# A change to a kernel

A Trainium2 kernel in Tile for eight cores. Each change is traced through the code before it is run; then its result is given, and at the end why.

## The inputs

From the reference program:

~~~python
kernel_name = 'mk_xattn_ffn_d1_seqx_r4_490dae'
~~~

The reference program's inputs, by name, type and shape, before any split over the cores:

~~~text
x: bfloat16 [2, 1024, 256]
ctx_1024: bfloat16 [2, 77, 256]
L0_xattn_W_attn: bfloat16 [256, 768]
L0_xattn_b_attn: bfloat16 [768]
L0_xattn_W_proj: bfloat16 [256, 256]
L0_xattn_b_proj: bfloat16 [256]
L0_ffn_W_fc: bfloat16 [1024, 256]
L0_ffn_ln_w: bfloat16 [1024]
L0_ffn_ln_b: bfloat16 [1024]
L0_ffn_W_proj: bfloat16 [256, 1024]
~~~

## The kernel

This version passes the check below.

~~~python
from contextlib import ExitStack
from concourse import bass, mybir
BF = mybir.dt.bfloat16
F32 = mybir.dt.float32
I32 = mybir.dt.int32
AL = mybir.AluOpType
AF = mybir.ActivationFunctionType
AX = mybir.AxisListType
EXT = 80
NK = 9
NEG = -1e30
UNITS = [[[0, 1], [2, 3, 4]], [[0, 1], [2, 3], [4, 5], [6, 7, 8]]]
def input_shard_spec():
    return {"x": ("core_a", None, None), "ctx_1024": ("core_a", None, None)}
def kernel(tc, ins, outs):
    nc = tc.nc
    with ExitStack() as es:
        Kern(tc, nc, ins, outs[0], es).run()
class Kern:
    def __init__(self, tc, nc, ins, out, es):
        self.tc, self.nc, self.ins, self.out = tc, nc, ins, out
        self.cp = es.enter_context(tc.sbuf_pool(name="const", bufs=1))
        self.wk = es.enter_context(tc.sbuf_pool(name="work", bufs=3))
        self.pp = es.enter_context(tc.sbuf_pool(name="pt", bufs=4))
        self.ps_s = es.enter_context(tc.psum_pool(name="ps_s", bufs=2))
        self.ps_a = es.enter_context(tc.psum_pool(name="ps_a", bufs=2))
        self.ps_m = es.enter_context(tc.psum_pool(name="ps_m", bufs=2))
    def ct(self, shape, dt, name):
        return self.cp.tile(shape, dt, name=name)
    def pm(self):
        return self.ps_m.tile([128, 512], F32, name="pm")
    def loads(self):
        nc, ins, ct = self.nc, self.ins, self.ct
        x, ctx, b_attn = ins["x"], ins["ctx_1024"], ins["L0_xattn_b_attn"]
        w_proj = ins["L0_xattn_W_proj"]
        self.xt = ct([128, 8, 256], BF, "xt")
        xv = x[0].rearrange("(t p) d -> p t d", p=128)
        def xl(eng, t2):
            eng.dma_start(out=self.xt[:, 2 * t2:2 * t2 + 2, :], in_=xv[:, 2 * t2:2 * t2 + 2, :])
        self.wa = ct([128, 2, 768], BF, "wa")
        self.brow = ct([4, 128], BF, "brow")
        self.ctxs = ct([77, 256], BF, "ctxs")
        self.bvv = ct([128, 3, 256], BF, "bvv")
        self.wTf = ct([128, 2, 1024], BF, "wTf")
        self.wTo = ct([128, 8, 256], BF, "wTo")
        self.wp = ct([128, 4, 256], BF, "wp")
        self.lnr = ct([16, 128], BF, "lnr")
        self.ones_f = ct([1, 2], F32, "ones_f")
        nc.vector.memset(self.ones_f[:], 0.0)
        xl(nc.sync, 0)
        nc.scalar.dma_start(out=self.brow[:], in_=b_attn[0:512].rearrange("(t p) -> t p", p=128))
        xl(nc.sync, 1)
        nc.scalar.dma_start(out=self.ctxs[:], in_=ctx[0])
        nc.sync.dma_start(out=self.wa[:], in_=ins["L0_xattn_W_attn"].rearrange("(k p) c -> p k c", p=128))
        xl(nc.scalar, 2)
        nc.sync.dma_start(out=self.bvv[:], in_=b_attn[512:768].rearrange("(o q c) -> o q c", o=1, q=1).broadcast_to([128, 3, 256]))
        xl(nc.scalar, 3)
        dmy = ct([1, 2], F32, "dmy")
        nc.scalar.activation(out=dmy[:], in_=self.ones_f[:], func=AF.Exp)
        nc.sync.dma_start_transpose(out=self.wTf[:], in_=ins["L0_ffn_W_fc"][:, :])
        nc.sync.dma_start_transpose(out=self.wTo[:], in_=ins["L0_ffn_W_proj"][:, :])
        nc.sync.dma_start(out=self.lnr[0:8, :], in_=ins["L0_ffn_ln_w"].rearrange("(t p) -> t p", p=128))
        nc.sync.dma_start(out=self.lnr[8:16, :], in_=ins["L0_ffn_ln_b"].rearrange("(t p) -> t p", p=128))
        nc.vector.memset(self.wp[:].rearrange("p a b -> p (a b)").bitcast(F32), 0.0)
        wpv = w_proj.rearrange("(g h r) d -> h r g d", g=4, h=4, r=16)
        for h in range(4):
            nc.sync.dma_start(out=self.wp[32 * h:32 * h + 16, :, :], in_=wpv[h])
        nc.sync.dma_start(out=self.wp[16:17, 0, :], in_=ins["L0_xattn_b_proj"].rearrange("(o c) -> o c", o=1))
    def consts(self):
        nc, ct = self.nc, self.ct
        IS = self.IS = ct([128, 160], BF, "IS")
        self.ident = IS[:, 0:128]
        V = self.V = ct([128, NK, 16, 32], BF, "V")
        self.Vi = V[:].rearrange("p k h c -> p (k h c)").bitcast(I32)
        pidx = ct([128, 1], I32, "pidx")
        nc.gpsimd.iota(pidx[:], pattern=[[0, 1]], base=0, channel_multiplier=1)
        nc.gpsimd.memset(IS[:, 0:128], 1.0)
        nc.gpsimd.affine_select(out=IS[:, 0:128], in_=IS[:, 0:128], pattern=[[1, 128]], compare_op=AL.is_equal, fill=0.0, base=0, channel_multiplier=-1)
        xi = ct([128, 211], F32, "xi")
        nc.gpsimd.iota(xi[:], pattern=[[1, 211]], base=-84, channel_multiplier=0, allow_small_or_imprecise_dtypes=True)
        ii = ct([128, 2, 32], F32, "ii")
        nc.gpsimd.iota(ii[:], pattern=[[0, 2], [1, 32]], base=0, channel_multiplier=0, allow_small_or_imprecise_dtypes=True)
        self.mhalf = ct([128, 2], F32, "mhalf")
        nc.gpsimd.memset(self.mhalf[:], -0.5)
        rowm = self.rowm = ct([128, 2], F32, "rowm")
        nc.gpsimd.memset(rowm[:], 1.0)
        nc.gpsimd.affine_select(out=rowm[:, 0:1], in_=rowm[:, 0:1], pattern=[[0, 1]], compare_op=AL.is_ge, fill=0.0, base=-80, channel_multiplier=1)
        nc.gpsimd.affine_select(out=rowm[:, 1:2], in_=rowm[:, 1:2], pattern=[[0, 1]], compare_op=AL.is_ge, fill=0.0, base=76, channel_multiplier=-1)
        self.onec0 = ct([128, 1], F32, "onec0")
        nc.gpsimd.tensor_tensor(out=self.onec0[:], in0=rowm[:, 0:1], in1=rowm[:, 1:2], op=AL.add)
        j = self.j = nc.gpsimd.partition_id() % 4
        nc.gpsimd.tensor_copy(out=IS[:, 128:160], in_=IS[:, 0:128].rearrange("p (g u) -> p g u", u=4)[:, :, bass.ds(j, 1)])
        nc.gpsimd.memset(self.Vi[:, 0:512], 0x3F803F80)
        self.xnT = ct([128, 2, 1152], BF, "xnT")
        self.KT = ct([128, 2, 1152], BF, "KT")
        nc.vector.memset(self.xnT[:, :, 0:EXT], 0.0)
        nc.vector.memset(self.xnT[:, :, 1104:1152], 0.0)
        nc.vector.memset(self.KT[:, :, 64:EXT], 0.0)
        nc.vector.memset(self.KT[:, :, 1104:1152], 0.0)
        nc.vector.memset(self.KT[:, :, 592:640], 0.0)
        nc.vector.memset(self.xnT[:, :, 592:640], 0.0)
        self.ones = ct([128, 32], BF, "ones")
        nc.vector.memset(self.ones[:], 1.0)
        c32i = ct([128, 2], I32, "c32i")
        nc.vector.tensor_single_scalar(c32i[:, 0:1], pidx[:], 31, op=AL.bitwise_and)
        nc.vector.tensor_scalar(out=c32i[:, 1:2], in0=pidx[:], scalar1=4, scalar2=1, op0=AL.logical_shift_right, op1=AL.bitwise_and)
        cf = ct([128, 4], F32, "cf")
        nc.vector.tensor_scalar(out=cf[:, 0:1], in0=c32i[:, 0:1], scalar1=4.0, scalar2=None, op0=AL.mult)
        nc.vector.tensor_copy(out=cf[:, 1:2], in_=c32i[:, 0:1])
        nc.vector.tensor_copy(out=cf[:, 3:4], in_=c32i[:, 1:2])
        nc.vector.tensor_scalar(out=cf[:, 2:3], in0=cf[:, 3:4], scalar1=-1.0, scalar2=1.0, op0=AL.mult, op1=AL.add)
        self.pmk = ct([128, 2, 128], BF, "pmk")
        nc.vector.tensor_copy(out=self.pmk[:], in_=cf[:, 2:4].unsqueeze(2).broadcast_to([128, 2, 128]))
        lx = ct([128, 211], F32, "lx")
        nc.vector.tensor_scalar(out=lx[:], in0=xi[:], scalar1=cf[:, 0:1], scalar2=None, op0=AL.subtract)
        la = ct([128, 211], F32, "la")
        nc.vector.tensor_single_scalar(la[:], lx[:], 0.0, op=AL.is_ge)
        self.lext = ct([128, 211], BF, "lext")
        nc.vector.scalar_tensor_tensor(out=self.lext[:], in0=lx[:], scalar=3.0, in1=la[:], op0=AL.is_le, op1=AL.mult)
        self.R = ct([128, 2, 32], BF, "R")
        nc.vector.tensor_scalar(out=self.R[:], in0=ii[:], scalar1=cf[:, 1:2], scalar2=NEG, op0=AL.is_le, op1=AL.mult)
        self.LL = ct([128, 208], BF, "LL")
    def consts2(self):
        nc, ct = self.nc, self.ct
        nc.gpsimd.tensor_copy(out=self.LL[:], in_=self.lext[:, bass.ds(3 - self.j, 208)])
        nc.gpsimd.tensor_copy(out=self.V[:, 0, :, 16:32], in_=self.onec0[:].unsqueeze(1).broadcast_to([128, 16, 16]))
        nc.gpsimd.memset(self.Vi[:, 512:1280], 0x3F803F80)
    def consts3(self):
        nc = self.nc
        nc.vector.tensor_scalar(out=self.bvv[:, 0, :], in0=self.bvv[:, 0, :], scalar1=self.rowm[:, 0:1], scalar2=None, op0=AL.mult)
    def ln_stats(self, tp):
        nc = self.nc
        st = self.wk.tile([128, 2, 6], F32, name="st")
        mv = self.wk.tile([128, 2, 2], F32, name="mv")
        for q in range(2):
            nc.vector.bn_stats(out=st[:, q, :], in_=self.xt[:, 2 * tp + q, :])
        for q in range(2):
            nc.vector.bn_aggr(out=mv[:, q, :], in_=st[:, q, :])
        ve = self.wk.tile([128, 2], F32, name="ve")
        nc.vector.tensor_scalar_add(ve[:], mv[:, :, 1], 1e-5)
        rs = self.wk.tile([128, 2], F32, name="rs")
        nc.gpsimd.tensor_tensor(out=rs[:], in0=ve[:], in1=self.mhalf[:], op=AL.pow)
        self.lnd[tp] = (mv, rs)
    def ln_apply(self, tp):
        nc = self.nc
        mv, rs = self.lnd[tp]
        for q in range(2):
            t = 2 * tp + q
            xn = self.wk.tile([128, 256], BF, name="xn")
            nc.vector.tensor_scalar(out=xn[:], in0=self.xt[:, t, :], scalar1=mv[:, q, 0:1], scalar2=rs[:, q:q + 1], op0=AL.subtract, op1=AL.mult)
            pt = self.pm()
            for hf in range(2):
                nc.tensor.matmul(pt[:, 160 * hf:160 * hf + 160], lhsT=xn[:, 128 * hf:128 * hf + 128], rhs=self.IS[:], start=True, stop=True)
            ptv = pt[:, 0:320].rearrange("p (h c) -> p h c", h=2)
            nc.scalar.copy(out=self.xnT[:, :, EXT + 128 * t:EXT + 128 * t + 128], in_=ptv[:, :, 0:128])
            nc.scalar.copy(out=self.xqT[:, :, 32 * t:32 * t + 32], in_=ptv[:, :, 128:160])
    def k_proj(self, n, hf, eng="act"):
        nc = self.nc
        pk = self.pm()
        for kd in range(2):
            nc.tensor.matmul(pk[:], lhsT=self.wa[:, kd, 256 + 128 * hf:384 + 128 * hf], rhs=self.xnT[:, kd, EXT + 512 * n:EXT + 512 * n + 512], start=(kd == 0), stop=(kd == 1))
        o = self.KT[:, hf, EXT + 512 * n:EXT + 512 * n + 512]
        if eng == "act":
            nc.scalar.activation(out=o, in_=pk[:], func=AF.Identity, bias=self.bcol[:, 2 + hf:3 + hf])
        else:
            nc.vector.tensor_scalar(out=o, in0=pk[:], scalar1=self.bcol[:, 2 + hf:3 + hf], scalar2=None, op0=AL.add)
    def q_proj(self, n):
        nc = self.nc
        pq = self.pm()
        for hf in range(2):
            for kd in range(2):
                nc.tensor.matmul(pq[:, 128 * hf:128 * hf + 128], lhsT=self.wa[:, kd, 128 * hf:128 * hf + 128], rhs=self.xqT[:, kd, 128 * n:128 * n + 128], start=(kd == 0), stop=(kd == 1))
        for hf in range(2):
            nc.vector.scalar_tensor_tensor(out=self.QT[:, hf, :, 128 * n:128 * n + 128], in0=pq[:, 128 * hf:128 * hf + 128].unsqueeze(1).broadcast_to([128, 2, 128]),
                                           scalar=self.bcol[:, hf:hf + 1], in1=self.pmk[:], op0=AL.add, op1=AL.mult)
    def v_proj(self, ks):
        nc = self.nc
        pv = self.pm()
        for q, k in enumerate(ks):
            o = pv[:, 256 * q:256 * q + 256]
            for kd in range(2):
                nc.tensor.matmul(o, lhsT=self.xnT[:, kd, 128 * k:128 * k + 128], rhs=self.wa[:, kd, 512:768], start=(kd == 0), stop=(kd == 1 and k != 0), skip_group_check=True)
            if k == 0:
                nc.tensor.matmul(o, lhsT=self.IS[0:77, 0:128], rhs=self.ctxs[:], start=False, stop=True, skip_group_check=True)
        n = len(ks)
        b0 = 0 if ks[0] == 0 else 1
        nc.vector.tensor_tensor(out=self.V[:, ks[0]:ks[0] + n, :, 0:16], in0=pv[:, 0:256 * n].rearrange("p (t h c) -> p t h c", t=n, h=16),
                                in1=self.bvv[:, b0:b0 + n, :].rearrange("p t (h c) -> p t h c", h=16), op=AL.add)
    def kwin(self, s, k):
        lo, hi = 128 * s, 128 * s + 128
        i0 = 0 if k == 0 else 32 * k - 20
        return max(lo, i0), hi, i0
    def s_unit(self, s, g, ui):
        nc = self.nc
        u = UNITS[s][ui]
        hf = g // 2
        wins = [self.kwin(s, k) for k in u]
        offs, o = [], 0
        for a, b, _ in wins:
            offs.append(o)
            o += 2 * (b - a)
        sps = self.ps_s.tile([128, 2, 512], F32, name="sps")
        for q, k in enumerate(u):
            a, b, i0 = wins[q]
            n = b - a
            ml, mh = max(a, i0), min(b, i0 + 32)
            for pi in range(2):
                r = (2 * g + pi) % 4
                rs_ = slice(32 * r, 32 * r + 32)
                ov = sps[:, pi, offs[q]:offs[q] + 2 * n].rearrange("p (h c) -> p h c", h=2)
                nc.tensor.matmul(ov, lhsT=self.KT[rs_, hf, 128 * k:128 * k + 128], rhs=self.QT[rs_, hf, :, a:b], start=(q == 0), stop=False, skip_group_check=True)
            if mh > ml:
                for pi in range(2):
                    r = (2 * g + pi) % 4
                    rs_ = slice(32 * r, 32 * r + 32)
                    ov = sps[:, pi, offs[q]:offs[q] + 2 * n].rearrange("p (h c) -> p h c", h=2)
                    LLs = self.LL[rs_, 0:128] if k == 0 else self.LL[rs_, 80:208]
                    nc.tensor.matmul(ov[:, :, ml - a:mh - a], lhsT=LLs, rhs=self.R[rs_, :, ml - i0:mh - i0], start=False, stop=False, skip_group_check=True)
        self.su[(s, g, ui)] = (sps, wins, offs, o)
    def exp_unit(self, s, g, ui):
        sps, wins, offs, o = self.su[(s, g, ui)]
        P = self.pp.tile([128, 2, 512], BF, name="P")
        self.nc.scalar.activation(out=P[:, :, 0:o], in_=sps[:, :, 0:o], func=AF.Exp, scale=0.25)
        self.pu[(s, g, ui)] = P
    def pv_unit(self, s, g, ui):
        nc = self.nc
        _, wins, offs, o = self.su[(s, g, ui)]
        P = self.pu[(s, g, ui)]
        u = UNITS[s][ui]
        kl = NK if s else 5
        if ui == 0:
            self.acc[(s, g)] = self.ps_a.tile([128, 512], F32, name="acc")
        acc = self.acc[(s, g)]
        for q, k in enumerate(u):
            a, b, i0 = wins[q]
            n = b - a
            for h in range(4):
                pi, par = h // 2, h % 2
                pv = P[:, pi, offs[q] + par * n:offs[q] + par * n + n]
                nc.tensor.matmul(acc[32 * h:32 * h + 32, a - 128 * s:b - 128 * s], lhsT=self.V[:, k, 4 * g + h, :], rhs=pv, start=(k == 0), stop=(k == kl - 1), skip_group_check=True, tile_position=(0, 32 * h))
    def norm(self, s, g):
        nc = self.nc
        acc = self.acc[(s, g)]
        yq = self.wk.tile([128, 4, 32], F32, name="yq")
        nc.vector.transpose(out=yq[:].rearrange("p b c -> p (b c)"), in_=acc[:, 0:128])
        rec = self.wk.tile([128, 4], F32, name="rec")
        nc.vector.reciprocal(out=rec[:], in_=yq[:, :, 16])
        yn = self.wk.tile([128, 4, 32], BF, name="yn")
        nc.vector.tensor_tensor(out=yn[:], in0=yq[:], in1=rec[:].unsqueeze(2).broadcast_to([128, 4, 32]), op=AL.mult)
        nc.vector.transpose(out=self.yT[:, s, g, :], in_=yn[:].rearrange("p b c -> p (b c)"))
    def wq_gamma(self, w, wid):
        nc = self.nc
        wf = w[:].rearrange("p a b -> p (a b)")
        ab = self.ct([128, 2048], BF, "wabs%d" % wid)
        nc.vector.tensor_single_scalar(ab[:].bitcast(I32), wf.bitcast(I32), 0x7FFF7FFF, op=AL.bitwise_and)
        pg = self.pm()
        for c in range(4):
            nc.tensor.matmul(pg[32 * c:32 * c + 32, :], lhsT=self.ones[:], rhs=ab[:, 512 * c:512 * c + 512], start=True, stop=True, tile_position=(0, 32 * c))
        gs = self.ct([128, 1], F32, "gs%d" % wid)
        nc.vector.tensor_reduce(out=gs[:], in_=pg[:], axis=AX.X, op=AL.add)
        return gs
    def wq_thr(self, gs, wid):
        nc = self.nc
        p2 = self.pm()
        nc.tensor.matmul(p2[:, 0:1], lhsT=self.q32[:], rhs=gs[:], start=True, stop=True)
        th = self.ct([128, 2], F32, "th%d" % wid)
        nc.vector.tensor_scalar(out=th[:, 0:1], in0=p2[:, 0:1], scalar1=1.0 / (1024 * 256), scalar2=1e-6, op0=AL.mult, op1=AL.add)
        nc.vector.tensor_single_scalar(th[:, 1:2], th[:, 0:1], -0.5, op=AL.mult)
        nc.vector.tensor_single_scalar(th[:, 0:1], th[:, 0:1], 0.5, op=AL.mult)
        return th
    def wq_tern(self, w, th, wid, out):
        nc = self.nc
        wf = w[:].rearrange("p a b -> p (a b)")
        qa = self.ct([128, 2048], BF, "qa%d" % wid)
        qb = self.ct([128, 2048], BF, "qb%d" % wid)
        nc.vector.tensor_scalar(out=qa[:], in0=wf, scalar1=th[:, 0:1], scalar2=None, op0=AL.is_gt)
        nc.vector.tensor_scalar(out=qb[:], in0=wf, scalar1=th[:, 1:2], scalar2=None, op0=AL.is_lt)
        nc.gpsimd.tensor_tensor(out=out[:].rearrange("p a b -> p (a b)"), in0=qa[:], in1=qb[:], op=AL.subtract)
    def wconst(self):
        nc, ct = self.nc, self.ct
        self.q32 = ct([128, 128], F32, "q32")
        nc.gpsimd.memset(self.q32[:], 1.0 / 32.0)
    def lnw_cols(self):
        nc = self.nc
        pl = self.pm()
        nc.tensor.matmul(pl[:, 0:16], lhsT=self.lnr[:], rhs=self.IS[0:16, 0:16], start=True, stop=True)
        self.lwb = self.ct([128, 16], F32, "lwb")
        nc.vector.tensor_copy(out=self.lwb[:], in_=pl[:, 0:16])
        self.lbr = self.ct([128, 8, 32], BF, "lbr")
        nc.vector.tensor_copy(out=self.lbr[:], in_=self.lwb[:, 8:16].unsqueeze(2).broadcast_to([128, 8, 32]))
    def wpr_scale(self):
        nc = self.nc
        for ht in range(8):
            nc.vector.tensor_scalar(out=self.wpr[:, ht, 0:256], in0=self.wqT[:, ht, :], scalar1=self.lwb[:, ht:ht + 1], scalar2=None, op0=AL.mult)
    def wcol(self):
        nc = self.nc
        pc = self.pm()
        for r in range(2):
            for c in range(4):
                ht = 4 * r + c
                nc.tensor.matmul(pc[32 * c:32 * c + 32, 0:256], lhsT=self.ones[:], rhs=self.wpr[:, ht, 0:256], start=(r == 0), stop=(r == 1), tile_position=(0, 32 * c), skip_group_check=True)
        pb = self.pm()
        for r in range(2):
            for c in range(4):
                ht = 4 * r + c
                nc.tensor.matmul(pb[32 * c:32 * c + 32, 0:256], lhsT=self.lbr[:, ht, :], rhs=self.wqT[:, ht, :], start=(r == 0), stop=(r == 1), tile_position=(0, 32 * c), skip_group_check=True)
        cs = self.ct([128, 512], F32, "cs")
        nc.vector.tensor_copy(out=cs[:, 0:256], in_=pc[:, 0:256])
        nc.vector.tensor_copy(out=cs[:, 256:512], in_=pb[:, 0:256])
        self.cs = cs
    def wcol2(self):
        nc = self.nc
        p2 = self.pm()
        nc.tensor.matmul(p2[:], lhsT=self.q32[:], rhs=self.cs[:], start=True, stop=True)
        self.cneg = self.ct([128, 256], F32, "cneg")
        nc.vector.tensor_scalar(out=self.cneg[:], in0=p2[:, 0:256], scalar1=-1.0, scalar2=None, op0=AL.mult)
        self.bW = self.ct([128, 256], F32, "bW")
        nc.vector.tensor_copy(out=self.bW[:], in_=p2[:, 256:512])
    def post_a(self, s):
        nc = self.nc
        px = self.ps_a.tile([128, 512], F32, name="acc")
        self.px = getattr(self, "px", {})
        self.px[s] = px
        nc.tensor.matmul(px[:, 0:256], lhsT=self.ident, rhs=self.xown[:, s, :], start=True, stop=False, skip_group_check=True)
        for g in range(4):
            nc.tensor.matmul(px[:, 0:256], lhsT=self.yT[:, s, g, :], rhs=self.wp[:, g, :], start=False, stop=(g == 3), skip_group_check=True)
        st = self.wk.tile([128, 6], F32, name="st1")
        nc.vector.bn_stats(out=st[:], in_=px[:, 0:256])
        mv = self.wk.tile([128, 2], F32, name="mv1")
        nc.vector.bn_aggr(out=mv[:], in_=st[:])
        ve = self.wk.tile([128, 1], F32, name="ve1")
        nc.vector.tensor_scalar_add(ve[:], mv[:, 1:2], 1e-5)
        rs = self.wk.tile([128, 1], F32, name="rs1")
        nc.gpsimd.tensor_tensor(out=rs[:], in0=ve[:], in1=self.mhalf[:, 0:1], op=AL.pow)
        self.pa[s] = (mv, rs)
    def post_b(self, s, act):
        nc = self.nc
        px = self.px[s]
        mv, rs = self.pa[s]
        xn = self.wk.tile([128, 256], BF, name="xn1")
        nc.vector.tensor_scalar(out=xn[:], in0=px[:, 0:256], scalar1=mv[:, 0:1], scalar2=rs[:], op0=AL.subtract, op1=AL.mult)
        pt = px
        for hf in range(2):
            nc.tensor.matmul(pt[:, 256 + 128 * hf:384 + 128 * hf], lhsT=xn[:, 128 * hf:128 * hf + 128], rhs=self.ident, start=True, stop=True, skip_group_check=True)
        x2T = self.wk.tile([128, 2, 128], BF, name="x2T")
        (nc.scalar.copy if act else nc.vector.tensor_copy)(out=x2T[:, 0, :], in_=pt[:, 256:384])
        nc.vector.tensor_copy(out=x2T[:, 1, :], in_=pt[:, 384:512])
        xb = self.ct([128, 256], F32, "xb%d" % s)
        nc.vector.tensor_tensor(out=xb[:], in0=px[:, 0:256], in1=self.bW[:], op=AL.add)
        self.pb_[s] = (x2T, xb)
    def post_c(self, s):
        nc = self.nc
        x2T, xb = self.pb_[s]
        ph = [self.pm(), self.pm()]
        for hb in range(2):
            for q in range(4):
                ht = hb * 4 + q
                for kd in range(2):
                    nc.tensor.matmul(ph[hb][:, 128 * q:128 * q + 128], lhsT=self.wqf[:, kd, 128 * ht:128 * ht + 128], rhs=x2T[:, kd, :], start=(kd == 0), stop=(kd == 1))
        self.ph[s] = ph
    def post_d(self, s):
        nc = self.nc
        gT = self.ct([128, 8, 128], BF, "gT%d" % s)
        for hb in range(2):
            nc.scalar.activation(out=gT[:, 4 * hb:4 * hb + 4, :], in_=self.ph[s][hb][:].rearrange("p (a b) -> p a b", a=4), func=AF.Gelu)
        self.gT[s] = gT
    def post_e(self, s, dst):
        nc = self.nc
        gT = self.gT[s]
        x2T, xb = self.pb_[s]
        pp = self.ps_s.tile([128, 2, 512], F32, name="sps")
        po, pg = pp[:, 0, :], pp[:, 1, :]
        for ht in range(8):
            nc.tensor.matmul(po[:, 0:257], lhsT=gT[:, ht, :], rhs=self.wpr[:, ht, 0:257], start=(ht == 0), stop=(ht == 7))
            nc.tensor.matmul(pg[:, 0:128], lhsT=gT[:, ht, :], rhs=gT[:, ht, :], start=(ht == 0), stop=(ht == 7))
        mu = self.wk.tile([128, 4], F32, name="mu")
        junk = self.wk.tile([128, 128], F32, name="junk")
        nc.vector.tensor_scalar(out=mu[:, 0:1], in0=po[:, 256:257], scalar1=1.0 / 1024, scalar2=None, op0=AL.mult)
        nc.vector.tensor_tensor(out=mu[:, 2:3], in0=mu[:, 0:1], in1=mu[:, 0:1], op=AL.mult)
        nc.vector.scalar_tensor_tensor(out=junk[:], in0=pg[:, 0:128], scalar=1.0 / 1024, in1=self.ident, op0=AL.mult, op1=AL.mult, accum_out=mu[:, 1:2])
        nc.vector.tensor_scalar(out=mu[:, 3:4], in0=mu[:, 1:2], scalar1=mu[:, 2:3], scalar2=1e-5, op0=AL.subtract, op1=AL.add)
        rs2 = self.wk.tile([128, 1], F32, name="rs2")
        nc.gpsimd.tensor_tensor(out=rs2[:], in0=mu[:, 3:4], in1=self.mhalf[:, 0:1], op=AL.pow)
        t1 = self.wk.tile([128, 256], F32, name="t1")
        nc.vector.scalar_tensor_tensor(out=t1[:], in0=self.cneg[:], scalar=mu[:, 0:1], in1=po[:, 0:256], op0=AL.mult, op1=AL.add)
        nc.vector.scalar_tensor_tensor(out=dst, in0=t1[:], scalar=rs2[:], in1=xb[:], op0=AL.mult, op1=AL.add)
    def run(self):
        tc, nc, ct = self.tc, self.nc, self.ct
        self.lnd, self.su, self.pu = {}, {}, {}
        self.pa, self.pb_, self.ph, self.gT = {}, {}, {}, {}
        outt = [ct([128, 256], BF, "outt%d" % s) for s in range(2)]
        recv = [ct([128, 8, 256], BF, "recv%d" % s) for s in range(2)]
        self.yT = ct([128, 2, 4, 128], BF, "yT")
        self.xqT = ct([128, 2, 256], BF, "xqT")
        self.QT = ct([128, 2, 2, 256], BF, "QT")
        self.bcol = ct([128, 4], F32, "bcol")
        self.wqf = ct([128, 2, 1024], BF, "wqf")
        self.wqT = ct([128, 8, 256], BF, "wqT")
        self.wpr = ct([128, 8, 258], BF, "wpr")
        self.acc = {}
        self.xown = ct([128, 2, 256], BF, "xown")
        x = self.ins["x"]
        with tc.manual_schedule():
            self.loads()
            self.consts()
            self.ln_stats(0)
            self.ln_stats(1)
            pb = self.pm()
            nc.tensor.matmul(pb[:, 0:4], lhsT=self.brow[:], rhs=self.IS[0:4, 0:4], start=True, stop=True)
            nc.scalar.copy(out=self.bcol[:], in_=pb[:, 0:4])
            pc = self.pm()
            for hf in range(2):
                nc.tensor.matmul(pc[:, 77 * hf:77 * hf + 77], lhsT=self.ctxs[:, 128 * hf:128 * hf + 128], rhs=self.IS[0:77, 0:77], start=True, stop=True)
            nc.scalar.copy(out=self.KT[:, :, 0:77], in_=pc[:, 0:154].rearrange("p (h c) -> p h c", h=2))
            self.ln_apply(0)
            self.ln_stats(2)
            self.ln_apply(1)
            self.consts2()
            self.ln_stats(3)
            self.q_proj(0)
            self.k_proj(0, 0)
            self.consts3()
            self.s_unit(0, 0, 0)
            self.exp_unit(0, 0, 0)
            self.v_proj([0, 1])
            self.s_unit(0, 0, 1)
            self.exp_unit(0, 0, 1)
            self.v_proj([2, 3])
            nc.gpsimd.memset(self.Vi[:, 1280:2304], 0x3F803F80)
            self.pv_unit(0, 0, 0)
            self.v_proj([4])
            self.k_proj(0, 1, "dve")
            nc.gpsimd.dma_start(out=self.xown[:], in_=x[0].rearrange("(s p u) d -> p s u d", s=2, u=4)[:, :, bass.ds(self.j, 1), :])
            self.wconst()
            units = [(0, g, u) for g in range(4) for u in range(2)] + [(1, g, u) for g in range(4) for u in range(4)]
            fill = {}
            def at(i, f, *a):
                fill.setdefault(i, []).append((f, a))
            at(0, self.ln_apply, 2)
            at(1, self.ln_apply, 3)
            at(2, self.q_proj, 1)
            at(2, self.k_proj, 1, 0)
            at(3, self.v_proj, [5, 6])
            at(4, self.v_proj, [7, 8])
            at(5, self.k_proj, 1, 1, "dve")
            at(7, self.v_proj, [4])
            st = {}
            at(7, lambda: st.update(g0=self.wq_gamma(self.wTo, 0)))
            at(8, lambda: st.update(t0=self.wq_thr(st["g0"], 0)))
            at(8, self.lnw_cols)
            at(9, lambda: self.wq_tern(self.wTo, st["t0"], 0, self.wqT))
            at(10, lambda: st.update(g1=self.wq_gamma(self.wTf, 1)))
            at(11, lambda: st.update(t1=self.wq_thr(st["g1"], 1)))
            at(11, lambda: self.wq_tern(self.wTf, st["t1"], 1, self.wqf))
            at(12, self.wpr_scale)
            at(13, self.wcol)
            at(14, self.wcol2)
            at(14, lambda: nc.gpsimd.memset(self.wpr[:, :, 256:258], 1.0))
            at(16, self.post_a, 0)
            at(18, self.post_b, 0, False)
            at(20, self.post_c, 0)
            n = len(units)
            for i in range(n):
                if i + 2 < n:
                    self.s_unit(*units[i + 2])
                    self.exp_unit(*units[i + 2])
                if i > 0:
                    self.pv_unit(*units[i])
                s, g, u = units[i]
                if u == len(UNITS[s]) - 1:
                    self.norm(s, g)
                for f, a in fill.get(i, []):
                    f(*a)
            outv = self.out.rearrange("b (s p u) d -> s b p u d", s=2, u=4)
            def store(s):
                for b in range(2):
                    eng = nc.sync if b == 0 else nc.scalar
                    eng.dma_start(out=outv[s, b], in_=recv[s][:, 4 * b:4 * b + 4, :])
            self.post_a(1)
            self.post_d(0)
            self.post_b(1, True)
            self.post_e(0, outt[0][:])
            with tc.collective(replica_groups=[list(range(8))], shared_outs=[recv[0][:], recv[1][:]], sems=2) as cc:
                i0 = cc.remote_dma_broadcast_einops(recv[0][:], outt[0][:], remote_sem=cc.sems[0], repeat="R p f -> S p R f")
                self.post_c(1)
                self.post_d(1)
                self.post_e(1, outt[1][:])
                i1 = cc.remote_dma_broadcast_einops(recv[1][:], outt[1][:], remote_sem=cc.sems[1], repeat="R p f -> S p R f")
                cc.wait_inc(cc.sems[0], i0, acquire=[recv[0][:]])
                store(0)
                cc.wait_inc(cc.sems[1], i1, acquire=[recv[1][:]])
                store(1)
~~~

## The check

Each version is built for the chip and then run in the instruction-level simulator with its race detector on. The run must end, and the outputs must be finite and agree with the reference within bounds. A version can fail by a data race, a semaphore race, a deadlock, NaN or inf, wrong values, a read of memory that it has not written, or a refusal by the build. The simulator fills memory that was never written with NaN and refuses most reads of bytes that still belong to an earlier tile. Tile gives a tile its slot at its first write; tiles of one tag take their slots in the order in which the code first writes them, while other ready work may be reordered; a deadlock over slots is found when the kernel is built.

## Change 1, to the kernel above

~~~diff
--- before.py
+++ after.py
@@ -22,9 +22,9 @@
         self.cp = es.enter_context(tc.sbuf_pool(name="const", bufs=1))
         self.wk = es.enter_context(tc.sbuf_pool(name="work", bufs=3))
         self.pp = es.enter_context(tc.sbuf_pool(name="pt", bufs=4))
-        self.ps_s = es.enter_context(tc.psum_pool(name="ps_s", bufs=2))
-        self.ps_a = es.enter_context(tc.psum_pool(name="ps_a", bufs=2))
-        self.ps_m = es.enter_context(tc.psum_pool(name="ps_m", bufs=2))
+        self.ps_s = es.enter_context(tc.psum_pool(name="ps_s", bufs=3))
+        self.ps_a = es.enter_context(tc.psum_pool(name="ps_a", bufs=1))
+        self.ps_m = es.enter_context(tc.psum_pool(name="ps_m", bufs=1))
     def ct(self, shape, dt, name):
         return self.cp.tile(shape, dt, name=name)
     def pm(self):
@@ -47,6 +47,10 @@
         self.lnr = ct([16, 128], BF, "lnr")
         self.ones_f = ct([1, 2], F32, "ones_f")
         nc.vector.memset(self.ones_f[:], 0.0)
+        dmy = ct([1, 2], F32, "dmy")
+        nc.scalar.activation(out=dmy[:], in_=self.ones_f[:], func=AF.Exp)
+        self.wrm = ct([128, 512], BF, "wrm")
+        nc.vector.memset(self.wrm[:], 0.0)
         xl(nc.sync, 0)
         nc.scalar.dma_start(out=self.brow[:], in_=b_attn[0:512].rearrange("(t p) -> t p", p=128))
         xl(nc.sync, 1)
@@ -55,8 +59,6 @@
         xl(nc.scalar, 2)
         nc.sync.dma_start(out=self.bvv[:], in_=b_attn[512:768].rearrange("(o q c) -> o q c", o=1, q=1).broadcast_to([128, 3, 256]))
         xl(nc.scalar, 3)
-        dmy = ct([1, 2], F32, "dmy")
-        nc.scalar.activation(out=dmy[:], in_=self.ones_f[:], func=AF.Exp)
         nc.sync.dma_start_transpose(out=self.wTf[:], in_=ins["L0_ffn_W_fc"][:, :])
         nc.sync.dma_start_transpose(out=self.wTo[:], in_=ins["L0_ffn_W_proj"][:, :])
         nc.sync.dma_start(out=self.lnr[0:8, :], in_=ins["L0_ffn_ln_w"].rearrange("(t p) -> t p", p=128))
@@ -111,6 +113,10 @@
         nc.vector.tensor_scalar(out=cf[:, 2:3], in0=cf[:, 3:4], scalar1=-1.0, scalar2=1.0, op0=AL.mult, op1=AL.add)
         self.pmk = ct([128, 2, 128], BF, "pmk")
         nc.vector.tensor_copy(out=self.pmk[:], in_=cf[:, 2:4].unsqueeze(2).broadcast_to([128, 2, 128]))
+        self.cc = (cf, xi, ii)
+    def consts_b(self):
+        nc, ct = self.nc, self.ct
+        cf, xi, ii = self.cc
         lx = ct([128, 211], F32, "lx")
         nc.vector.tensor_scalar(out=lx[:], in0=xi[:], scalar1=cf[:, 0:1], scalar2=None, op0=AL.subtract)
         la = ct([128, 211], F32, "la")
@@ -141,38 +147,59 @@
         rs = self.wk.tile([128, 2], F32, name="rs")
         nc.gpsimd.tensor_tensor(out=rs[:], in0=ve[:], in1=self.mhalf[:], op=AL.pow)
         self.lnd[tp] = (mv, rs)
-    def ln_apply(self, tp):
-        nc = self.nc
+    def slot(self):
+        return self.ps_s.tile([128, 2, 512], F32, name="sps")
+    def warm(self, n):
+        t = self.pm()
+        for _ in range(n):
+            self.nc.tensor.matmul(t[:], lhsT=self.wrm[:, 0:128], rhs=self.wrm[:], start=True, stop=True)
+    def ln_norm(self, tp):
         mv, rs = self.lnd[tp]
+        self.xn[tp] = []
         for q in range(2):
-            t = 2 * tp + q
-            xn = self.wk.tile([128, 256], BF, name="xn")
-            nc.vector.tensor_scalar(out=xn[:], in0=self.xt[:, t, :], scalar1=mv[:, q, 0:1], scalar2=rs[:, q:q + 1], op0=AL.subtract, op1=AL.mult)
-            pt = self.pm()
+            xn = self.wk.tile([128, 256], BF, name="xn%d" % q)
+            self.nc.vector.tensor_scalar(out=xn[:], in0=self.xt[:, 2 * tp + q, :], scalar1=mv[:, q, 0:1], scalar2=rs[:, q:q + 1], op0=AL.subtract, op1=AL.mult)
+            self.xn[tp].append(xn)
+    def ln_T(self, tp, split):
+        nc = self.nc
+        pt = self.slot()
+        for q in range(2):
             for hf in range(2):
-                nc.tensor.matmul(pt[:, 160 * hf:160 * hf + 160], lhsT=xn[:, 128 * hf:128 * hf + 128], rhs=self.IS[:], start=True, stop=True)
-            ptv = pt[:, 0:320].rearrange("p (h c) -> p h c", h=2)
-            nc.scalar.copy(out=self.xnT[:, :, EXT + 128 * t:EXT + 128 * t + 128], in_=ptv[:, :, 0:128])
-            nc.scalar.copy(out=self.xqT[:, :, 32 * t:32 * t + 32], in_=ptv[:, :, 128:160])
-    def k_proj(self, n, hf, eng="act"):
-        nc = self.nc
-        pk = self.pm()
+                nc.tensor.matmul(pt[:, q, 160 * hf:160 * hf + 160], lhsT=self.xn[tp][q][:, 128 * hf:128 * hf + 128], rhs=self.IS[:], start=True, stop=True, skip_group_check=True)
+        ptv = pt[:, :, 0:320].rearrange("p q (h c) -> p q h c", h=2)
+        c0 = EXT + 256 * tp
+        xo = self.xnT[:, :, c0:c0 + 256].rearrange("p h (q c) -> p q h c", q=2)
+        if split:
+            for q in range(2):
+                nc.scalar.copy(out=xo[:, q], in_=ptv[:, q, :, 0:128])
+        else:
+            nc.scalar.copy(out=xo, in_=ptv[:, :, :, 0:128])
+        nc.scalar.copy(out=self.xqT[:, :, 64 * tp:64 * tp + 64].rearrange("p h (q c) -> p q h c", q=2), in_=ptv[:, :, :, 128:160])
+    def k_proj(self, pk, n, hf, eng="act"):
+        nc = self.nc
         for kd in range(2):
-            nc.tensor.matmul(pk[:], lhsT=self.wa[:, kd, 256 + 128 * hf:384 + 128 * hf], rhs=self.xnT[:, kd, EXT + 512 * n:EXT + 512 * n + 512], start=(kd == 0), stop=(kd == 1))
+            nc.tensor.matmul(pk, lhsT=self.wa[:, kd, 256 + 128 * hf:384 + 128 * hf], rhs=self.xnT[:, kd, EXT + 512 * n:EXT + 512 * n + 512], start=(kd == 0), stop=(kd == 1))
         o = self.KT[:, hf, EXT + 512 * n:EXT + 512 * n + 512]
         if eng == "act":
-            nc.scalar.activation(out=o, in_=pk[:], func=AF.Identity, bias=self.bcol[:, 2 + hf:3 + hf])
+            nc.scalar.activation(out=o, in_=pk, func=AF.Identity, bias=self.bcol[:, 2 + hf:3 + hf])
         else:
-            nc.vector.tensor_scalar(out=o, in0=pk[:], scalar1=self.bcol[:, 2 + hf:3 + hf], scalar2=None, op0=AL.add)
-    def q_proj(self, n):
-        nc = self.nc
-        pq = self.pm()
+            nc.vector.tensor_scalar(out=o, in0=pk, scalar1=self.bcol[:, 2 + hf:3 + hf], scalar2=None, op0=AL.add)
+    def q_mm(self, pq, n):
+        nc = self.nc
         for hf in range(2):
             for kd in range(2):
                 nc.tensor.matmul(pq[:, 128 * hf:128 * hf + 128], lhsT=self.wa[:, kd, 128 * hf:128 * hf + 128], rhs=self.xqT[:, kd, 128 * n:128 * n + 128], start=(kd == 0), stop=(kd == 1))
-        for hf in range(2):
-            nc.vector.scalar_tensor_tensor(out=self.QT[:, hf, :, 128 * n:128 * n + 128], in0=pq[:, 128 * hf:128 * hf + 128].unsqueeze(1).broadcast_to([128, 2, 128]),
-                                           scalar=self.bcol[:, hf:hf + 1], in1=self.pmk[:], op0=AL.add, op1=AL.mult)
+    def q_ev(self, pq, n, hf):
+        self.nc.vector.scalar_tensor_tensor(out=self.QT[:, hf, :, 128 * n:128 * n + 128], in0=pq[:, 128 * hf:128 * hf + 128].unsqueeze(1).broadcast_to([128, 2, 128]),
+                                            scalar=self.bcol[:, hf:hf + 1], in1=self.pmk[:], op0=AL.add, op1=AL.mult)
+    def qk1(self):
+        sl = self.slot()
+        self.q_mm(sl[:, 0, :], 1)
+        self.k_proj(sl[:, 1, :], 1, 0)
+        self.q_ev(sl[:, 0, :], 1, 0)
+        self.q_ev(sl[:, 0, :], 1, 1)
+    def k_m(self, n, hf, eng):
+        self.k_proj(self.pm()[:], n, hf, eng)
     def v_proj(self, ks):
         nc = self.nc
         pv = self.pm()
@@ -199,7 +226,7 @@
         for a, b, _ in wins:
             offs.append(o)
             o += 2 * (b - a)
-        sps = self.ps_s.tile([128, 2, 512], F32, name="sps")
+        sps = self.slot()
         for q, k in enumerate(u):
             a, b, i0 = wins[q]
             n = b - a
@@ -294,12 +321,12 @@
             nc.vector.tensor_scalar(out=self.wpr[:, ht, 0:256], in0=self.wqT[:, ht, :], scalar1=self.lwb[:, ht:ht + 1], scalar2=None, op0=AL.mult)
     def wcol(self):
         nc = self.nc
-        pc = self.pm()
+        sl = self.slot()
+        pc, pb = sl[:, 0, :], sl[:, 1, :]
         for r in range(2):
             for c in range(4):
                 ht = 4 * r + c
                 nc.tensor.matmul(pc[32 * c:32 * c + 32, 0:256], lhsT=self.ones[:], rhs=self.wpr[:, ht, 0:256], start=(r == 0), stop=(r == 1), tile_position=(0, 32 * c), skip_group_check=True)
-        pb = self.pm()
         for r in range(2):
             for c in range(4):
                 ht = 4 * r + c
@@ -351,7 +378,8 @@
     def post_c(self, s):
         nc = self.nc
         x2T, xb = self.pb_[s]
-        ph = [self.pm(), self.pm()]
+        sl = self.slot()
+        ph = [sl[:, 0, :], sl[:, 1, :]]
         for hb in range(2):
             for q in range(4):
                 ht = hb * 4 + q
@@ -362,13 +390,13 @@
         nc = self.nc
         gT = self.ct([128, 8, 128], BF, "gT%d" % s)
         for hb in range(2):
-            nc.scalar.activation(out=gT[:, 4 * hb:4 * hb + 4, :], in_=self.ph[s][hb][:].rearrange("p (a b) -> p a b", a=4), func=AF.Gelu)
+            nc.scalar.activation(out=gT[:, 4 * hb:4 * hb + 4, :], in_=self.ph[s][hb].rearrange("p (a b) -> p a b", a=4), func=AF.Gelu)
         self.gT[s] = gT
     def post_e(self, s, dst):
         nc = self.nc
         gT = self.gT[s]
         x2T, xb = self.pb_[s]
-        pp = self.ps_s.tile([128, 2, 512], F32, name="sps")
+        pp = self.slot()
         po, pg = pp[:, 0, :], pp[:, 1, :]
         for ht in range(8):
             nc.tensor.matmul(po[:, 0:257], lhsT=gT[:, ht, :], rhs=self.wpr[:, ht, 0:257], start=(ht == 0), stop=(ht == 7))
@@ -386,7 +414,7 @@
         nc.vector.scalar_tensor_tensor(out=dst, in0=t1[:], scalar=rs2[:], in1=xb[:], op0=AL.mult, op1=AL.add)
     def run(self):
         tc, nc, ct = self.tc, self.nc, self.ct
-        self.lnd, self.su, self.pu = {}, {}, {}
+        self.lnd, self.su, self.pu, self.xn = {}, {}, {}, {}
         self.pa, self.pb_, self.ph, self.gT = {}, {}, {}, {}
         outt = [ct([128, 256], BF, "outt%d" % s) for s in range(2)]
         recv = [ct([128, 8, 256], BF, "recv%d" % s) for s in range(2)]
@@ -403,74 +431,84 @@
         with tc.manual_schedule():
             self.loads()
             self.consts()
+            self.warm(4)
+            pb = self.ps_a.tile([128, 512], F32, name="acc")
+            nc.tensor.matmul(pb[:, 0:4], lhsT=self.brow[:], rhs=self.IS[0:4, 0:4], start=True, stop=True, skip_group_check=True)
+            for hf in range(2):
+                nc.tensor.matmul(pb[:, 64 + 77 * hf:64 + 77 * hf + 77], lhsT=self.ctxs[:, 128 * hf:128 * hf + 128], rhs=self.IS[0:77, 0:77], start=True, stop=True, skip_group_check=True)
+            nc.scalar.copy(out=self.bcol[:], in_=pb[:, 0:4])
+            nc.scalar.copy(out=self.KT[:, :, 0:77], in_=pb[:, 64:218].rearrange("p (h c) -> p h c", h=2))
+            self.warm(4)
             self.ln_stats(0)
             self.ln_stats(1)
-            pb = self.pm()
-            nc.tensor.matmul(pb[:, 0:4], lhsT=self.brow[:], rhs=self.IS[0:4, 0:4], start=True, stop=True)
-            nc.scalar.copy(out=self.bcol[:], in_=pb[:, 0:4])
-            pc = self.pm()
-            for hf in range(2):
-                nc.tensor.matmul(pc[:, 77 * hf:77 * hf + 77], lhsT=self.ctxs[:, 128 * hf:128 * hf + 128], rhs=self.IS[0:77, 0:77], start=True, stop=True)
-            nc.scalar.copy(out=self.KT[:, :, 0:77], in_=pc[:, 0:154].rearrange("p (h c) -> p h c", h=2))
-            self.ln_apply(0)
+            self.ln_norm(0)
+            self.ln_norm(1)
+            self.consts_b()
+            self.consts2()
+            self.consts3()
             self.ln_stats(2)
-            self.ln_apply(1)
-            self.consts2()
-            self.ln_stats(3)
-            self.q_proj(0)
-            self.k_proj(0, 0)
-            self.consts3()
+            self.ln_T(0, True)
+            self.ln_T(1, True)
+            sl = self.slot()
+            self.q_mm(sl[:, 0, :], 0)
+            self.k_proj(sl[:, 1, :], 0, 0)
+            self.q_ev(sl[:, 0, :], 0, 0)
             self.s_unit(0, 0, 0)
             self.exp_unit(0, 0, 0)
+            self.ln_norm(2)
             self.v_proj([0, 1])
             self.s_unit(0, 0, 1)
             self.exp_unit(0, 0, 1)
-            self.v_proj([2, 3])
+            self.q_ev(sl[:, 0, :], 0, 1)
+            self.ln_stats(3)
             nc.gpsimd.memset(self.Vi[:, 1280:2304], 0x3F803F80)
-            self.pv_unit(0, 0, 0)
-            self.v_proj([4])
-            self.k_proj(0, 1, "dve")
             nc.gpsimd.dma_start(out=self.xown[:], in_=x[0].rearrange("(s p u) d -> p s u d", s=2, u=4)[:, :, bass.ds(self.j, 1), :])
             self.wconst()
-            units = [(0, g, u) for g in range(4) for u in range(2)] + [(1, g, u) for g in range(4) for u in range(4)]
+            self.v_proj([2, 3])
+            batches = [[(0, g, 0), (0, g, 1)] for g in range(4)] + [[(1, g, 2 * e), (1, g, 2 * e + 1)] for g in range(4) for e in range(2)]
             fill = {}
             def at(i, f, *a):
                 fill.setdefault(i, []).append((f, a))
-            at(0, self.ln_apply, 2)
-            at(1, self.ln_apply, 3)
-            at(2, self.q_proj, 1)
-            at(2, self.k_proj, 1, 0)
+            at(0, self.v_proj, [4])
+            at(0, self.k_m, 0, 1, "dve")
+            at(0, self.ln_T, 2, False)
+            at(0, self.ln_norm, 3)
+            at(1, self.ln_T, 3, False)
+            at(2, self.qk1)
+            at(3, self.v_proj, [4])
             at(3, self.v_proj, [5, 6])
             at(4, self.v_proj, [7, 8])
-            at(5, self.k_proj, 1, 1, "dve")
-            at(7, self.v_proj, [4])
+            at(5, self.k_m, 1, 1, "dve")
             st = {}
-            at(7, lambda: st.update(g0=self.wq_gamma(self.wTo, 0)))
-            at(8, lambda: st.update(t0=self.wq_thr(st["g0"], 0)))
-            at(8, self.lnw_cols)
-            at(9, lambda: self.wq_tern(self.wTo, st["t0"], 0, self.wqT))
-            at(10, lambda: st.update(g1=self.wq_gamma(self.wTf, 1)))
-            at(11, lambda: st.update(t1=self.wq_thr(st["g1"], 1)))
-            at(11, lambda: self.wq_tern(self.wTf, st["t1"], 1, self.wqf))
-            at(12, self.wpr_scale)
-            at(13, self.wcol)
-            at(14, self.wcol2)
-            at(14, lambda: nc.gpsimd.memset(self.wpr[:, :, 256:258], 1.0))
-            at(16, self.post_a, 0)
-            at(18, self.post_b, 0, False)
-            at(20, self.post_c, 0)
-            n = len(units)
-            for i in range(n):
-                if i + 2 < n:
-                    self.s_unit(*units[i + 2])
-                    self.exp_unit(*units[i + 2])
-                if i > 0:
-                    self.pv_unit(*units[i])
-                s, g, u = units[i]
+            at(5, lambda: st.update(g0=self.wq_gamma(self.wTo, 0)))
+            at(6, lambda: st.update(t0=self.wq_thr(st["g0"], 0)))
+            at(6, lambda: self.wq_tern(self.wTo, st["t0"], 0, self.wqT))
+            at(6, self.lnw_cols)
+            at(7, lambda: st.update(g1=self.wq_gamma(self.wTf, 1)))
+            at(7, lambda: st.update(t1=self.wq_thr(st["g1"], 1)))
+            at(7, lambda: self.wq_tern(self.wTf, st["t1"], 1, self.wqf))
+            at(8, self.wpr_scale)
+            at(9, self.wcol)
+            at(9, self.wcol2)
+            at(8, lambda: nc.gpsimd.memset(self.wpr[:, :, 256:258], 1.0))
+            at(9, self.post_a, 0)
+            at(10, self.post_b, 0, False)
+            n = len(batches)
+            for b in range(n):
+                if b + 1 < n:
+                    self.s_unit(*batches[b + 1][0])
+                    self.s_unit(*batches[b + 1][1])
+                    self.exp_unit(*batches[b + 1][0])
+                for q in range(2):
+                    self.pv_unit(*batches[b][q])
+                s, g, u = batches[b][1]
                 if u == len(UNITS[s]) - 1:
                     self.norm(s, g)
-                for f, a in fill.get(i, []):
+                for f, a in fill.get(b, []):
                     f(*a)
+                if b + 1 < n:
+                    self.exp_unit(*batches[b + 1][1])
+            self.post_c(0)
             outv = self.out.rearrange("b (s p u) d -> s b p u d", s=2, u=4)
             def store(s):
                 for b in range(2):
~~~

### Trace

1. Hunks, in the diff's order.
 - Pools: `ps_s` 3 bufs (two-bank tiles), `ps_a` 1, `ps_m` 1.
 - `loads`: `dmy` Exp moves to the front; new `wrm` [128,512] with a memset.
 - `consts` splits; the tail becomes `consts_b`, fed by `self.cc`.
 - `ln_apply` becomes `ln_norm` (tags xn0, xn1) and `ln_T` (one `sps` slot per pair); new `slot`, `warm`, `q_mm`, `q_ev`, `qk1`, `k_m`; `k_proj` receives its PSUM view.
 - `s_unit`, `wcol`, `post_c` and `post_e` take `self.slot()`; `post_d` drops `[:]`.
 - `run`: set-up PSUM goes to tag `acc`; units become 12 batches; the fills are renumbered; `post_c(0)` follows the loop.

2. PSUM space. `ps_s` is 3 × 2 = 6 banks, `ps_a` 1 and `ps_m` 1, which makes 8. The Trainium skill's PSUM page gives 8 banks per partition, so it fits exactly.

3. `wrm` and `dmy`. `wrm` is memset before `warm(4)` reads it. `ones_f` is memset before the Exp. Warm results are never read, and each matmul has start and stop set. SBUF growth is about 1 KiB for `wrm` plus one extra xn tag; small.

4. Set-up tile `pb` in tag `acc`. Columns 0:4 and 64:218 are each written by start/stop matmuls in one bank. A later start clears bits, not data (the Trainium skill's PSUM page), and nothing accumulates. The two scalar copies finish its use, long before the first pv. Sound.

5. `consts_b`, `consts2`, `consts3`. `lext` is written in `consts_b` and read in `consts2`; `LL` and `R` are ready before `s_unit(0, 0, 0)`. `self.cc` is set at the end of `consts`. No missing name.

6. `ln_T` shapes. `pt[:, :, 0:320]` viewed as p q h c is [128,2,2,160]. The destination `xo` is [128,2,2,128] over columns EXT+256tp. Each q lies in its own bank. xqT receives 64 columns per pair, which equals two times 32. The values match the old layout. Tag xn1 is shared with `post_b`, with the same shape and dtype; `ln_T(3)` ends its earlier use at fill 1.

7. `ps_s` slots, first trips. `ln_T(0)` takes A, `ln_T(1)` B, `sl` C, s(0,0,0) A, s(0,0,1) B. `q_ev(sl, 0, 1)` ends C before the loop. At b=0 s(0,1,0), s(0,1,1) and `ln_T(2)` can take the slots that `sl`, s(0,0,0) and s(0,0,1) give up. At b=1 the exp of (0,1,1) has been written at the end of b=0, so again two slots serve the s tiles and one the fill. At b=9 two s tiles plus `wcol` make three, and the exp of the first s tile precedes the fill. No slot here waits for later code.

8. `ps_m`, one slot. `wq_gamma` ends with `tensor_reduce`, `wq_thr` with its `tensor_scalar`, and `v_proj` with its add. Each use closes inside its function, so one slot suffices. P tiles: two for batch b and two for b+1, which equals bufs=4.

9. K and Q order. s(0,2,*) at b=1 needs hf=1 of KT and QT: `k_m, 0, 1` is in fill 0, `q_ev(.., 0, 1)` is before the loop. s(1,0,*) at b=3 needs `qk1` at fill 2, and s(1,2,*) at b=7 needs `k_m, 1, 1` at fill 5. Both come earlier.

10. V order. Does every pv follow its `v_proj`? Batch 0 is `[(0, g, 0), (0, g, 1)]` with g=0, and `UNITS[0][1]` is [2,3,4]. At b=0 `self.pv_unit(*batches[b][q])` runs before the fill, yet `at(0, self.v_proj, [4])` is the only first write of V[:,4,:,0:16] by values. What those bytes hold is the memset of Vi 512:1280, which covers k=2..4, all 1.0. So the read is of written memory, finite and wrong: kwin(0,4) gives columns 108..128, heads 0 to 3, with ones instead of V. Tile preserves the code's read-before-write order, so this error stands on every schedule. It is averaged over some 590 keys and goes through the projection; whether it exceeds the bounds cannot be read from the page.

11. `ps_a`, one slot; tag `acc` is used by both pv and `post_a`. Does each tile die before the next one's first write?
 - b=0: acc(0,0) is written by the pv units and closed by `norm(0,0)`. Good; likewise b=1..3.
 - b=4,5: acc(1,0) lives over two batches, closed by `norm` at b=5. No other acc tile is written in fills 4 and 5. Good. b=6,7 are the same for g=1.
 - b=8,9: acc(1,2) is closed by `norm(1,2)` at b=9. Fill 9 then runs `post_a(0)`, which takes the slot for px[0].
 - b=10: `pv_unit(1,3,0)` creates acc(1,3), and its first matmul needs the only slot. px[0] still has readers and writers: `at(10, self.post_b, 0, False)`, the fill of b=10, written after both pv units.

12. Following that place. `post_b(0)` reads `px[:, 0:256]`, transposes into `pt = px` columns 256:512 by two TensorE matmuls, copies them out, and forms `xb` from px. The release of px waits for all of these. In code order TensorE has `post_a(0)`, then s(1,3,2) and s(1,3,3), then the pv matmuls of (1,3,0), then `post_b`'s transposes. The pv matmul waits for px's release, the release waits for the transposes, and these stand behind the pv matmul on the same engine; the Trainium skill states that MATMULs start and complete in program order. That is a cycle.

13. Could reordering break it? `post_b` needs px, `pa[0]`, `ident` and `bW` (`wcol2`, fill 9), none of which depends on acc(1,3). A scheduler free to hoist it would escape. But the body is under `tc.manual_schedule()`, whose name says that the code's order is kept; its implementation is not printed. In the passing code px[0] had a second slot beside acc(1,2), and `post_b` at 18 came before acc(1,3) at 20, so no hoisting was ever needed there.

14. Tail. `post_a(1)` follows `norm(1,3)`; `post_b(1)` finishes px[1]. `post_c(0)`, `post_e(0)`, `post_c(1)` and `post_e(1)` share three slots in order. Fine.

15. Weighing. Two faults stand: the single `acc` slot held by px[0] across the pv of batch 10, and V[:,4] read as ones. The slot cycle would be met first, at build, if code order per engine is kept; otherwise the finite wrong V contribution remains. The forecast is a deadlock over the `acc` slot, with wrong values as the alternative.

Verdict before the run: it deadlocks (chance of passing: 5 in 100).

### Result

The version deadlocked.

~~~text
concourse.bass_interp.DeadlockException: Deadlock detected!
Tile acc_982 (needed by I-983, InstMatmult from kernel.py::267) is waiting for a slot of tag 'acc' (without tag= or offset=, a tile's tag is its name) of pool 'ps_a' (bufs=1); all of that tag's slots are held by acc_942.
If the tiles on a line above must be live at the same time, raise bufs= for their tag or give some of them another tag.
Core 0, ins I-984, InstMatmult from kernel.py::267 deadlocked waiting for instruction I-983, InstMatmult from kernel.py::267 to start in instruction I-984
Core 0, ins I-985, InstMatmult from kernel.py::267 deadlocked waiting for instruction I-984, InstMatmult from kernel.py::267 to start in instruction I-985
Core 0, ins I-987, InstMatmult from kernel.py::267 deadlocked waiting for instruction I-985, InstMatmult from kernels/tile_own_6
~~~

## Trying a fix

Steps 11 to 13 found it: acc_942 is likely px[0], acc_982 acc(1,3), and I-983 likely its first pv matmul, refused the one slot of ps_a. post_b(0) must precede batch 10. The wrong read of V[:,4] in step 10 needs v_proj([4]) before the loop.

~~~diff
--- before.py
+++ after.py
@@ -466,9 +466,9 @@
             self.wconst()
             self.v_proj([2, 3])
+            self.v_proj([4])
             batches = [[(0, g, 0), (0, g, 1)] for g in range(4)] + [[(1, g, 2 * e), (1, g, 2 * e + 1)] for g in range(4) for e in range(2)]
             fill = {}
             def at(i, f, *a):
                 fill.setdefault(i, []).append((f, a))
-            at(0, self.v_proj, [4])
             at(0, self.k_m, 0, 1, "dve")
             at(0, self.ln_T, 2, False)
@@ -493,5 +493,5 @@
             at(8, lambda: nc.gpsimd.memset(self.wpr[:, :, 256:258], 1.0))
             at(9, self.post_a, 0)
-            at(10, self.post_b, 0, False)
+            at(9, self.post_b, 0, False)
             n = len(batches)
             for b in range(n):
~~~

In fill 9 post_b(0) follows wcol2 and post_a(0), so bW and pa[0] are ready and px[0] is finished before acc(1,3) is first written. It takes no new PSUM slot, and x2T waits in a pool of three. The early v_proj([4]) has its columns from ln_T(1) and opens and closes its ps_m slot alone. The remaining risk is a fault in the restructured set-up that the deadlock hid. Chance of passing: 88 in 100.

The patched version passed the check.

The run confirms that the patched version builds and passes; it was not run on a chip. It cures the slot wait by ending px[0] in fill 9, and V[:,4] now gets its values before its first read. The two edits ran together, so neither is proven alone. The forecast's "has its columns from ln_T(1)" holds only for 512:592; columns 592:640 are the memset zeros.

## Why change 1 failed

The limit is `psum_pool(name="ps_a", bufs=1)`: a new `acc` tile can be written only after the last use of the one before it. In the first passing kernel `bufs=2` let px[0] live beside acc(1,2), and fill 18 ended px[0] before acc(1,3) was opened at unit 20. For V the rule is that `v_proj` must stand before the first pv of its key tile; there `self.v_proj([4])` stood before the loop.

On a chip. The build stops while the instructions are being ordered, so no program exists and nothing reaches a chip.

The trace in hindsight. The forecast of a deadlock was right. Steps 11 and 12 decided it.

Step 3 is false where it counts "one extra xn tag". The old code already had tags `xn` and `xn1`; the new code has `xn0` and `xn1`, so the count stays at two.

Step 13 left open whether `post_b` could be hoisted; the message shows that it was not.

Step 10's second fault is real in the code, and the patched version removes it. The failing version stopped before any values were computed.

To carry over. When a change cuts a PSUM pool to one buffer and moves work between loop trips, list for that tag each tile's first write and last use in code order. Where a new tile of the tag is first written between the two, check that no remaining use of the old tile stands behind that write, on the same engine or through what it depends on, as the transposes of `post_b(0)` did.
